# A change to a kernel

A Trainium2 kernel in Tile for eight cores. Each change is traced through the code before it is run; then its result is given, and at the end why.

## The inputs

From the reference program:

~~~python
kernel_name = 'mk_decoder_preln_d1_seqx_r4_195fe3'
~~~

The reference program's inputs, by name, type and shape, before any split over the cores:

~~~text
x: bfloat16 [16, 128, 1024]
ctx_4096: bfloat16 [16, 128, 1024]
L0_attn_Wq: bfloat16 [1024, 1024]
L0_attn_Wk: bfloat16 [1024, 256]
L0_attn_Wv: bfloat16 [1024, 256]
L0_attn_Wo: bfloat16 [1024, 1024]
L0_ffn_W_res: bfloat16 [16, 1024]
L0_ffn_W_pre: bfloat16 [4, 1024]
L0_ffn_W_post: bfloat16 [4, 1024]
L0_ffn_H_res_base: bfloat16 [4, 4]
L0_ffn_H_pre_base: bfloat16 [4]
L0_ffn_H_post_base: bfloat16 [4]
L0_ffn_gate: bfloat16 [1]
L0_ffn_W_branch: bfloat16 [256, 256]
~~~

## The kernel

This version passes the check below.

~~~python
import numpy as np
import ml_dtypes
from concourse import mybir
from concourse import replica_groups as rg
F32 = mybir.dt.float32
BF = mybir.dt.bfloat16
ALU = mybir.AluOpType
AF = mybir.ActivationFunctionType
X = mybir.AxisListType.X
NEG = -1.0e9
CORES = [list(range(8))]
SPLIT = 40
def input_shard_spec():
    s = (("core_a", "core_b", "hbm"), None, None)
    return {"x": s, "ctx_4096": s}
def _consts():
    n = 128
    t = np.arange(n)
    I = np.eye(n)
    def fwd(freqs, even):
        m = np.zeros((n, n))
        ang = 2 * np.pi * np.outer(t, freqs) / n
        m[:, :64] = np.cos(ang)
        m[:, 64:] = -np.sin(ang)
        if even:
            m[:, 64] = (-1.0) ** t
        return m
    fe = np.arange(64)
    fo = np.arange(64) + 0.5
    Fe, Fo = fwd(fe, True), fwd(fo, False)
    def inv(freqs, even, conj_first, scale):
        g1 = np.zeros((n, n))
        g2 = np.zeros((n, n))
        ang = 2 * np.pi * np.outer(freqs, t) / n
        c, s = np.cos(ang) * 2 / n, np.sin(ang) * 2 / n
        g1[:64], g1[64:] = c, c
        sgn = 1.0 if conj_first else -1.0
        g2[:64], g2[64:] = sgn * s, -sgn * s
        if even:
            g1[0] = 1.0 / n
            g1[64] = (-1.0) ** t / n
            g2[0] = 0
            g2[64] = 0
        return g1 * scale, g2 * scale
    G1, G2 = inv(fe, True, True, 1.0)
    Ge1, Ge2 = inv(fe, True, False, 0.5)
    Go1, Go2 = inv(fo, False, False, 0.5)
    D = I.copy()
    D[127, :] -= 1.0
    sel = np.zeros((n, n))
    sel[127, :] = 1.0
    invf = 1.0 / (500000.0 ** (np.arange(0, 32, 2) / 32.0))
    ang = np.outer(t, invf)
    cos = np.concatenate([np.cos(ang)] * 2, axis=1)
    sin = np.concatenate([-np.sin(ang), np.sin(ang)], axis=1)
    mN = np.where(t[None, :] > t[:, None], NEG, 0.0)
    def rep4(m):
        c = np.zeros((n, 4, n))
        for rho in range(4):
            for a in range(4):
                c[32 * rho : 32 * rho + 32, a] = m[32 * a : 32 * a + 32]
        return c.reshape(n, 4 * n)
    first = dict(ident=I, cos=cos, sin=sin)
    second = dict(mC=rep4(mN), mCT=rep4(mN.T), DFe=D @ Fe, DFo=D @ Fo, Fe=Fe, Fo=Fo, G1=G1, G2=G2, Ge1=Ge1, Ge2=Ge2, Go1=Go1, Go2=Go2, sel=sel)
    return first, second
def kernel(tc, ins, outs):
    nc = tc.nc
    V, S, T, G = nc.vector, nc.scalar, nc.tensor, nc.gpsimd
    out = outs[0]
    first, second = _consts()
    pools = []
    def bfarr(d):
        return np.concatenate([d[k] for k in d], axis=1).astype(ml_dtypes.bfloat16)
    import contextlib
    with contextlib.ExitStack() as es:
        cp = es.enter_context(tc.sbuf_pool(name="cp", bufs=1))
        wk = es.enter_context(tc.sbuf_pool(name="wk", bufs=2))
        w8 = es.enter_context(tc.sbuf_pool(name="w8", bufs=8))
        w4 = es.enter_context(tc.sbuf_pool(name="w4", bufs=4))
        big = es.enter_context(tc.sbuf_pool(name="big", bufs=1))
        wqp = es.enter_context(tc.sbuf_pool(name="wqp", bufs=2))
        psB = es.enter_context(tc.psum_pool(name="psB", bufs=1))
        NB = 8
        slots = [0.0] * NB
        sid = {}
        now = [0.0]
        def pb(dt=F32):
            w = 512 if dt == F32 else 1024
            k = min((s, i) for i, s in enumerate(slots) if s is not None)[1]
            t = psB.tile([128, w], dt, name="pb", tag="pb%d" % k)
            sid[id(t)] = (k, t)
            slots[k] = None
            return t
        def rel(t):
            slots[sid.pop(id(t))[0]] = now[0]
        def mm(o, l, r, start, stop, **kw):
            T.matmul(o, l, r, start=start, stop=stop, skip_group_check=True, **kw)
        S.preload_act_table_set("natural_log_exp_and_others")
        eps = cp.tile([128, 2], F32, name="eps")
        V.memset(eps[:, 0:1], 1e-5)
        V.memset(eps[:, 1:2], 1e-5 * 1.1920929e-07)
        wz = cp.tile([128, 512], BF, name="wz")
        V.memset(wz[:], 1.0)
        x = cp.tile([128, 2, 1024], BF, name="x")
        for b in range(2):
            nc.sync.dma_start(x[:, b], ins["x"][b])
        cst1 = cp.tile([128, sum(v.shape[1] for v in first.values())], BF, name="cst1")
        c1 = nc.inline_tensor(bfarr(first), name="cst_first")
        G.dma_start(cst1[:], c1[:, :])
        cst2 = cp.tile([128, sum(v.shape[1] for v in second.values())], BF, name="cst2")
        c2 = nc.inline_tensor(bfarr(second), name="cst_second")
        C = {}
        for tl, dd in ((cst1, first), (cst2, second)):
            o = 0
            for k, v in dd.items():
                C[k] = tl[:, o : o + v.shape[1]]
                o += v.shape[1]
        ident = C["ident"]
        wkv = cp.tile([128, 8, 512], BF, name="wkv")
        nc.sync.dma_start(wkv[:, :, 0:256], ins["L0_attn_Wk"][:, :].rearrange("(a p) n -> p a n", p=128))
        nc.sync.dma_start(wkv[:, :, 256:512], ins["L0_attn_Wv"][:, :].rearrange("(a p) n -> p a n", p=128))
        wqv = ins["L0_attn_Wq"][:, :].rearrange("(a p) n -> p a n", p=128)
        wqs = [wqp.tile([128, 8, 512], BF, name="wq") for h in range(2)]
        for h in range(2):
            for a in range(2):
                nc.sync.dma_start(wqs[h][:, 4 * a : 4 * a + 4], wqv[:, 4 * a : 4 * a + 4, 512 * h : 512 * h + 512])
        nc.sync.dma_start(cst2[:], c2[:, :])
        ctx = cp.tile([128, 2, 1024], BF, name="ctx")
        for b in range(2):
            nc.sync.dma_start(ctx[:, b], ins["ctx_4096"][b])
        wo = big.tile([128, 8, 1024], BF, name="wo", offset=0)
        wov = ins["L0_attn_Wo"][:, :].rearrange("(a p) n -> p a n", p=128)
        for a in range(2):
            nc.sync.dma_start(wo[:, 4 * a : 4 * a + 4], wov[:, 4 * a : 4 * a + 4])
        wb = cp.tile([128, 2, 256], BF, name="wb")
        nc.sync.dma_start(wb[:], ins["L0_ffn_W_branch"][:, :].rearrange("(a p) n -> p a n", p=128))
        wc = cp.tile([24, 1024], BF, name="wc")
        nc.sync.dma_start(wc[0:16], ins["L0_ffn_W_res"][:, :])
        nc.sync.dma_start(wc[16:20], ins["L0_ffn_W_pre"][:, :])
        nc.sync.dma_start(wc[20:24], ins["L0_ffn_W_post"][:, :])
        base = cp.tile([128, 25], BF, name="base")
        nc.sync.dma_start(base[:, 0:16], ins["L0_ffn_H_res_base"][:, :].flatten().partition_broadcast(128))
        nc.sync.dma_start(base[:, 16:20], ins["L0_ffn_H_pre_base"][:].partition_broadcast(128))
        nc.sync.dma_start(base[:, 20:24], ins["L0_ffn_H_post_base"][:].partition_broadcast(128))
        nc.sync.dma_start(base[:, 24:25], ins["L0_ffn_gate"][:].partition_broadcast(128))
        vO = cp.tile([128, 2, 8, 40], BF, name="vO")
        G.memset(vO[:], 1.0)
        warm = pb()
        for _ in range(12):
            mm(warm[:], wz[:, 0:128], wz[:], True, True)
        rel(warm)
        def ln_fin_t(st, tag):
            yield "V", 81, 130
            mv = wk.tile([128, 2], F32, name="mv" + tag)
            V.bn_aggr(mv[:], st[:])
            yield "S", 188, 130
            lv = wk.tile([128, 1], F32, name="lv" + tag)
            S.activation(lv[:], mv[:, 1:2], AF.Ln, bias=eps[:, 0:1])
            yield "S", 94, 150
            rs = wk.tile([128, 1], F32, name="rs" + tag)
            S.activation(rs[:], lv[:], AF.Exp, scale=-0.5)
            yield "V", 70, 130
            nmr = wk.tile([128, 1], F32, name="nmr" + tag)
            V.scalar_tensor_tensor(nmr[:], mv[:, 0:1], -1.0, rs[:], ALU.mult, ALU.mult)
            return mv, rs, nmr
        xT = cp.tile([128, 8, 2, 128], BF, name="xT")
        def ln1(b):
            st = wk.tile([128, 2, 6], F32, name="st")
            for h in range(2):
                V.bn_stats(st[:, h], x[:, b, 512 * h : 512 * h + 512])
                yield
            mv, rs, nmr = yield from ln_fin_t(st, "1")
            yield
            xh = wk.tile([128, 1024], BF, name="xh", tag="xh")
            V.tensor_scalar(xh[:], x[:, b], rs[:], nmr[:], ALU.mult, ALU.add)
            yield xh
        lns = [ln1(0), ln1(1)]
        xhs = []
        for b, n in ((0, 6), (1, 1), (0, 2), (1, 7)):
            for _ in range(n):
                r = next(lns[b])
                if r is not None and not isinstance(r, tuple):
                    xhs.append(r)
        for b in range(2):
            xh = xhs[b]
            pt = pb(BF)
            for k in range(8):
                T.transpose(pt[:, 128 * k : 128 * k + 128], xh[:, 128 * k : 128 * k + 128], ident)
            p3 = pt[:].rearrange("p (k t) -> p k t", k=8)
            S.copy(xT[:, 0:4, b], p3[:, 0:4])
            V.tensor_copy(xT[:, 4:8, b], p3[:, 4:8])
            rel(pt)
        qT = cp.tile([128, 8, 256], BF, name="qT")
        kT = cp.tile([128, 2, 256], BF, name="kT")
        def rope(q, n):
            t = w4.tile([128, 2, 512], BF, name="rt", tag="ta")
            w = 16 * n
            h3 = lambda ap: ap.rearrange("p (h d) -> p h d", d=32)
            q3, t1, t2 = h3(q), h3(t[:, 0, 0 : 32 * n]), h3(t[:, 1, 0 : 32 * n])
            cb = C["cos"].unsqueeze(1).to_broadcast([128, n, 32])
            sb = C["sin"].unsqueeze(1).to_broadcast([128, n, 32])
            yield "V", (66 + w) / 0.96, 0
            V.tensor_tensor(t1, q3, cb, op=ALU.mult)
            yield "V", (66 + w / 2) / 0.96, 0
            V.tensor_tensor(t2[:, :, 0:16], q3[:, :, 16:32], sb[:, :, 0:16], op=ALU.mult)
            yield "V", (66 + w / 2) / 0.96, 200
            V.tensor_tensor(t2[:, :, 16:32], q3[:, :, 0:16], sb[:, :, 16:32], op=ALU.mult)
            return t
        def proj(b, w):
            for h in range(2):
                yield "P", 1052, 0, 1 - h
                if h == 0:
                    p = pb()
                for a in range(4 * h, 4 * h + 4):
                    mm(p[:], xT[:, a, b], w[:, a], a == 0, a == 7)
            return p
        def t_kv(b):
            bs = slice(128 * b, 128 * b + 128)
            p = yield from proj(b, wkv)
            yield "S", 265, 150
            kn = w4.tile([128, 512], BF, name="kn", tag="tq")
            S.copy(kn[:, 0:256], p[:, 0:256])
            yield "S", 265, 0
            S.copy(vO[:, b, :, 0:32], p[:, 256:512].rearrange("p (g d) -> p g d", g=8))
            rel(p)
            t = yield from rope(kn[:, 0:256], 8)
            yield "P", 270, 0, 1
            pr = pb()
            for h in range(2):
                for i in range(2):
                    mm(pr[:, 128 * h : 128 * h + 128], t[:, i, 128 * h : 128 * h + 128], ident, i == 0, i == 1)
            yield "S", 265, 200
            S.copy(kT[:, :, bs], pr[:, 0:256].rearrange("p (h t) -> p h t", h=2))
            rel(pr)
        def t_q(b, hf):
            bs = slice(128 * b, 128 * b + 128)
            p = yield from proj(b, wqs[hf])
            yield "S", 480, 150
            qn = w4.tile([128, 512], BF, name="qn", tag="tq")
            S.copy(qn[:].rearrange("p (j r d) -> p j r d", j=4, r=4), p[:].rearrange("p (r j d) -> p j r d", j=4, r=4))
            rel(p)
            t = yield from rope(qn[:], 16)
            yield "P", 540, 0, 1
            pr = pb()
            for j in range(4):
                for i in range(2):
                    mm(pr[:, 128 * j : 128 * j + 128], t[:, i, 128 * j : 128 * j + 128], ident, i == 0, i == 1)
            yield "S", 480, 200
            S.copy(qT[:, 4 * hf : 4 * hf + 4, bs], pr[:].rearrange("p (j t) -> p j t", j=4))
            rel(pr)
        wcT = cp.tile([128, 8, 24], BF, name="wcT")
        g1 = cp.tile([128, 4], F32, name="g1")
        csum = cp.tile([128, 24], F32, name="csum")
        gi = cp.tile([128, 16], F32, name="gi")
        omg = cp.tile([128, 1], F32, name="omg")
        def t_wc():
            yield "P", 300, 0, 1
            pw = pb(BF)
            for k in range(8):
                T.transpose(pw[:, 24 * k : 24 * k + 24], wc[0:24, 128 * k : 128 * k + 128], ident[0:24, 0:24])
            yield "S", 210, 150
            S.copy(wcT[:], pw[:, 0:192].rearrange("p (k n) -> p k n", k=8))
            rel(pw)
            yield "P", 200, 0, 1
            ps = pb()
            for k in range(8):
                mm(ps[:, 0:24], wz[:, 0:128], wcT[:, k], k == 0, k == 7)
            yield "S", 80, 150
            S.copy(csum[:], ps[:, 0:24])
            rel(ps)
            yield "V", 70, 130
            G.memset(gi[:], 0.0)
            V.tensor_scalar(g1[:, 0:1], base[:, 24:25], -80.0, None, ALU.max)
            yield "S", 94, 150
            S.activation(g1[:, 1:2], g1[:, 0:1], AF.Exp, scale=-1.0)
            yield "V", 70, 130
            V.tensor_scalar(g1[:, 2:3], g1[:, 1:2], 1.0, None, ALU.add)
            yield "V", 75, 130
            V.reciprocal(g1[:, 3:4], g1[:, 2:3])
            yield "V", 70, 130
            V.tensor_scalar(omg[:], g1[:, 3:4], -1.0, 1.0, ALU.mult, ALU.add)
            yield "V", 70, 130
            V.tensor_copy(gi[:, 0:16:5], omg[:].to_broadcast([128, 4]))
        SC = 1.0 / np.sqrt(32.0)
        x1s, Hs = {}, {}
        nms = []
        for k in range(2):
            nm = cp.tile([128, 4, 4, 32], BF, name="negm%d" % k)
            G.memset(nm[:], 0.0)
            nms.append(nm)
        cxT = {b: wk.tile([128, 8, 128], BF, name="ctxT") for b in range(2)}
        def t_att(b, hf):
            bs = slice(128 * b, 128 * b + 128)
            ctxT = cxT[b]
            cx = w4.tile([128, 512], BF, name="cx", tag="tc")
            negm = nms[hf]
            PTs, pcs, pt = {}, {}, []
            def red(r):
                V.tensor_reduce(negm[:].rearrange("p b r c -> p (b r c)")[:, 32 * r : 32 * r + 388 : 129], pn[r][:].rearrange("p (j k) -> p j k", j=4), axis=X, op=ALU.max, negate=True)
                rel(pn[r])
            def ex(r):
                if r % 2 == 0:
                    PTs[r // 2] = w4.tile([128, 1024], BF, name="PT")
                S.activation(PTs[r // 2][:, 512 * (r % 2) : 512 * (r % 2) + 512], pt[r][:], AF.Exp, scale=SC)
                rel(pt[r])
            def av(rp):
                yield "P", 460, 0, 1
                pcs[rp] = pb()
                for ri in range(2):
                    r = 2 * rp + ri
                    for j in range(4):
                        o = 33 * (4 * ri + j)
                        c = 512 * ri + 128 * j
                        mm(pcs[rp][:, o : o + 33], PTs[rp][:, c : c + 128], vO[:, b, 4 * hf + r, 0:33], True, True)
                pc3 = pcs[rp][:, 0:264].rearrange("p (e d) -> p e d", e=8)
                yield "V", 120, 130
                r8 = w4.tile([128, 8], F32, name="r8")
                V.reciprocal(r8[:], pc3[:, :, 32])
                c0 = 256 * rp
                yield "V", 335, 200
                V.tensor_tensor(cx[:, c0 : c0 + 256].rearrange("p (e d) -> p e d", e=8), pc3[:, :, 0:32], r8[:].unsqueeze(2).to_broadcast([128, 8, 32]), op=ALU.mult)
                rel(pcs[rp])
            yield "P", 750, 0, 4
            pn = [pb() for r in range(4)]
            for a in range(4):
                for r in range(4):
                    rs = slice(32 * r, 32 * r + 32)
                    mm(pn[r][32 * a : 32 * a + 32].rearrange("p (j k) -> p j k", j=4), ident[rs, rs], C["mC"][rs, 128 * a : 128 * a + 128].unsqueeze(1).to_broadcast([32, 4, 128]), True, False, tile_position=(32 * r, 32 * a))
            for j in range(4):
                for r in range(4):
                    rs = slice(32 * r, 32 * r + 32)
                    mm(pn[r][:, 128 * j : 128 * j + 128], qT[rs, 4 * hf + j, bs], kT[rs, hf, bs], False, j == 3, tile_position=(32 * r, 0))
            yield "mark", "nat%d%d" % (b, hf)
            for r in range(4):
                yield "V", 598, 200 if r == 3 else 0
                red(r)
            yield "P", 270, 0, 1
            tn = pb()
            for j in range(4):
                mm(tn[:, 128 * j : 128 * j + 128], negm[:, j].rearrange("p r c -> p (r c)"), ident, True, True)
            yield "S", 480, -400
            nT = w4.tile([128, 512], BF, name="nT", tag="te")
            S.copy(nT[:], tn[:])
            now[0] += 400
            rel(tn)
            yield "P", 800, 0, 4
            for r in range(4):
                pt.append(pb())
            for a in range(4):
                for r in range(4):
                    rs = slice(32 * r, 32 * r + 32)
                    mm(pt[r][32 * a : 32 * a + 32].rearrange("p (j q) -> p j q", j=4), ident[rs, rs], C["mCT"][rs, 128 * a : 128 * a + 128].unsqueeze(1).to_broadcast([32, 4, 128]), True, False, tile_position=(32 * r, 32 * a))
            for r in range(4):
                rs = slice(32 * r, 32 * r + 32)
                mm(pt[r][:].rearrange("p (j q) -> p j q", j=4), kT[rs, hf, bs], qT[rs, 4 * hf : 4 * hf + 4, bs], False, False, tile_position=(32 * r, 0))
            yield "P", 300, 0
            for r in range(4):
                rs = slice(32 * r, 32 * r + 32)
                mm(pt[r][:], wz[rs, 0:128], nT[rs], False, True, tile_position=(32 * r, 0))
            yield "S", 480, 0
            ex(0)
            yield "S", 480, 0
            ex(1)
            yield "join", "/kv%d" % b
            yield "spawn", "a", av(0), 200
            yield "S", 480, 0
            ex(2)
            yield "S", 480, 0
            ex(3)
            yield "spawn", "b", av(1), 200
            yield "join", "a"
            yield "join", "b"
            yield "P", 240, 0, 1
            tp = pb(BF)
            for k in range(4):
                T.transpose(tp[:, 128 * k : 128 * k + 128], cx[:, 128 * k : 128 * k + 128], ident)
            yield "S", 480, 200
            S.copy(ctxT[:, 4 * hf : 4 * hf + 4].rearrange("p a q -> p (a q)"), tp[:, 0:512])
            rel(tp)
        def t_wo(b):
            ctxT = cxT[b]
            x1 = wk.tile([128, 1024], BF, name="x1")
            st = wk.tile([128, 2, 6], F32, name="st")
            for h in range(2):
                sl = slice(512 * h, 512 * h + 512)
                for half in range(2):
                    yield "P", 1060 + 260 * (1 - half), 0, 1 - half
                    if half == 0:
                        px = pb()
                        mm(px[:], ident, x[:, b, sl], True, False)
                    for m in range(4 * half, 4 * half + 4):
                        mm(px[:], ctxT[:, m], wo[:, m, sl], False, m == 7)
                yield "S", 480, 150
                S.copy(x1[:, sl], px[:])
                rel(px)
                yield "V", 602, 130
                V.bn_stats(st[:, h], x1[:, sl])
            mv, rs, nmr = yield from ln_fin_t(st, "2")
            yield "V", 320, 200
            x2h = wk.tile([128, 1024], BF, name="x2h")
            V.tensor_scalar(x2h[:], x1[:], rs[:], nmr[:], ALU.mult, ALU.add)
            x1s[b] = (x1, x2h)
        Vs = {}
        Vsp = [cp.tile([128, 2, 2, 1024], BF, name="Vsp%d" % b) for b in range(2)]
        for b in range(2):
            for h in range(2):
                for i, nm in enumerate(("Fe", "Fo")):
                    Vs[nm, b, h] = Vsp[b][:, i, 0, 512 * h : 512 * h + 512]
                    Vs[nm + "2", b, h] = Vsp[b][:, i, :, 512 * h : 512 * h + 512]
        def t_ctx(b):
            for h in range(2):
                for nm in ("Fe", "Fo"):
                    yield "P", 263, 0, 1
                    p = pb()
                    mm(p[:], C["D" + nm], ctx[:, b, 512 * h : 512 * h + 512], True, True)
                    yield "S", 480, 0
                    S.copy(Vs[nm, b, h], p[:])
                    rel(p)
            yield "D", 0, 3200
            nc.sync.dma_start(Vsp[b][0:64, :, 1], Vsp[b][64:128, :, 0])
            nc.sync.dma_start(Vsp[b][64:128, :, 1], Vsp[b][0:64, :, 0])
        def t_xat(b, h):
            x1, x2h = x1s[b]
            sl = slice(512 * h, 512 * h + 512)
            yield "P", 263, 0, 1
            p = pb()
            mm(p[:], C["Fe"], x2h[:, sl], True, True)
            yield "S", 480, 150
            qf = w4.tile([128, 512], BF, name="qf", tag="tq")
            S.copy(qf[:], p[:])
            rel(p)
            yield "V", 602, 200
            A = w4.tile([128, 2, 512], BF, name="A", tag="ta")
            V.tensor_tensor(A[:], qf[:].unsqueeze(1).to_broadcast([128, 2, 512]), Vs["Fe2", b, h], op=ALU.mult)
            yield "P", 600, 0, 1
            p = pb()
            for c in range(4):
                cs = slice(128 * c, 128 * c + 128)
                mm(p[:, cs], A[:, 0, cs], C["G1"], True, False)
                mm(p[:, cs], A[:, 1, cs], C["G2"], False, True)
            yield "S", 480, 150
            co = w4.tile([128, 4, 128], F32, name="co")
            S.copy(co[:].rearrange("p c l -> p (c l)"), p[:])
            rel(p)
            T9 = w4.tile([128, 4, 9], F32, name="T9")
            R = w4.tile([128, 4, 128], F32, name="R")
            for c in range(4):
                yield "V", 205, 0
                V.max(T9[:, c, 0:8], co[:, c])
            for c in range(4):
                yield "V", 205, 130 if c == 3 else 0
                V.match_replace(R[:, c], T9[:, c, 0:8], co[:, c], -3.0e38)
            yield "V", 602, 130
            V.tensor_reduce(T9[:, :, 8], R[:], axis=X, op=ALU.max)
            d9 = w4.tile([128, 4, 9], F32, name="d9")
            yield "V", 110, 130
            V.tensor_tensor(d9[:], T9[:], T9[:, :, 0:1].to_broadcast([128, 4, 9]), op=ALU.subtract)
            M = w4.tile([128, 4, 128], BF, name="M", tag="tm")
            E = w4.tile([128, 4, 128], BF, name="E", tag="te")
            def mask():
                yield "V", 602, 130
                V.tensor_tensor(M[:], co[:], T9[:, :, 8:9].to_broadcast([128, 4, 128]), op=ALU.is_ge)
            yield "spawn", "m", mask(), 300
            yield "S", 125, 150
            e9 = w4.tile([128, 4, 9], F32, name="e9")
            S.activation(e9[:], d9[:], AF.Exp)
            yield "V", 106, 150
            s9 = w4.tile([128, 4], F32, name="s9")
            V.tensor_reduce(s9[:], e9[:], axis=X, op=ALU.add)
            yield "S", 97, 150
            l9 = w4.tile([128, 4], F32, name="l9")
            S.activation(l9[:], s9[:], AF.Ln)
            yield "V", 73, 150
            nb = w4.tile([128, 4], F32, name="nb")
            V.scalar_tensor_tensor(nb[:], T9[:, :, 0], -1.0, l9[:], ALU.mult, ALU.subtract)
            for c in range(4):
                yield "S", 293, 150 if c == 3 else 0
                S.activation(E[:, c], co[:, c], AF.Exp, bias=nb[:, c : c + 1])
            yield "join", "m"
            yield "V", 335, 200
            W = w4.tile([128, 4, 128], BF, name="W", tag="tw")
            V.tensor_tensor(W[:], E[:], M[:], op=ALU.mult)
            yield "P", 240, 0, 1
            pt = pb(BF)
            for c in range(4):
                T.transpose(pt[:, 128 * c : 128 * c + 128], W[:, c], ident)
            yield "S", 480, 200
            WT = w4.tile([128, 512], BF, name="WT", tag="tc")
            S.copy(WT[:], pt[:, 0:512])
            rel(pt)
            yield "P", 530, 0, 2
            ps = []
            for f in ("e", "o"):
                p = pb()
                mm(p[:], C["F" + f], WT[:], True, True)
                ps.append(p)
            prs = {}
            def prod(fi, f):
                yield "S", 480, 150
                wf = w4.tile([128, 512], BF, name="wf", tag="tq")
                S.copy(wf[:], ps[fi][:])
                rel(ps[fi])
                yield "V", 602, 200
                prs[f] = w4.tile([128, 2, 512], BF, name="pr", tag="ta")
                V.tensor_tensor(prs[f][:], wf[:].unsqueeze(1).to_broadcast([128, 2, 512]), Vs["F" + f + "2", b, h], op=ALU.mult)
            yield "spawn", "e", prod(0, "e"), 0
            yield "spawn", "o", prod(1, "o"), 0
            yield "join", "e"
            yield "P", 1050, 0, 1
            px = pb()
            mm(px[:], C["sel"], ctx[:, b, sl], True, False)
            mm(px[:], ident, x1[:, sl], False, False)
            for i in (1, 2):
                mm(px[:], C["Ge%d" % i], prs["e"][:, i - 1], False, False)
            yield "join", "o"
            yield "P", 530, 0
            for i in (1, 2):
                mm(px[:], C["Go%d" % i], prs["o"][:, i - 1], False, i == 2)
            if (b, "x2") not in Hs:
                Hs[b, "x2"] = wk.tile([128, 1024], BF, name="x2", tag="xh")
                Hs[b, "st"] = wk.tile([128, 2, 6], F32, name="st")
            yield "S", 480, 150
            S.copy(Hs[b, "x2"][:, sl], px[:])
            rel(px)
            if (b, "x2T") not in Hs:
                Hs[b, "x2T"] = wk.tile([128, 1024], BF, name="x2T", bufs=2)
            x2T = Hs[b, "x2T"]
            def tr():
                yield "P", 240, 0, 1
                pt = pb(BF)
                for k in range(4):
                    T.transpose(pt[:, 128 * k : 128 * k + 128], Hs[b, "x2"][:, 512 * h + 128 * k : 512 * h + 128 * k + 128], ident)
                yield "S", 480, 200
                S.copy(x2T[:, sl], pt[:, 0:512])
                rel(pt)
            yield "spawn", "t", tr(), 0
            yield "V", 602, 130
            V.bn_stats(Hs[b, "st"][:, h], Hs[b, "x2"][:, sl])
            yield "join", "t"
        def t_ffa(b):
            x2 = Hs[b, "x2"]
            x2T = Hs[b, "x2T"]
            kk = wk.tile([128, 2, 4, 4], F32, name="kk")
            G.memset(kk[:], 0.0)
            mv = wk.tile([128, 2], F32, name="mv3")
            yield "V", 81, 130
            V.bn_aggr(mv[:], Hs[b, "st"][:])
            al = wk.tile([128, 4], F32, name="al")
            yield "S", 188, 130
            S.activation(al[:, 0:1], mv[:, 1:2], AF.Ln, bias=eps[:, 1:2], scale=1.0 + 1.1920929e-07)
            yield "S", 94, 150
            S.activation(al[:, 1:2], al[:, 0:1], AF.Exp, scale=-0.5)
            yield "P", 300, 0, 1
            pl = pb()
            for k in range(8):
                mm(pl[:, 0:24], x2T[:, 128 * k : 128 * k + 128], wcT[:, k], k == 0, k == 7)
            yield "V", 70, 130
            V.scalar_tensor_tensor(al[:, 2:3], mv[:, 0:1], -1.0, al[:, 1:2], ALU.mult, ALU.mult)
            L0 = wk.tile([128, 24], F32, name="L0")
            yield "V", 90, 130
            V.scalar_tensor_tensor(L0[:], csum[:], al[:, 2:3], base[:, 0:24], ALU.mult, ALU.add)
            L = wk.tile([128, 24], F32, name="L")
            yield "V", 90, 130
            V.scalar_tensor_tensor(L[:], pl[:, 0:24], al[:, 1:2], L0[:], ALU.mult, ALU.add)
            rel(pl)
            Hs[b, "L"] = (L, mv)
            yield "mark", "L%d" % b
            L4 = L[:, 0:16].rearrange("p (i j) -> p i j", i=4)
            rm = wk.tile([128, 4], F32, name="rm")
            yield "V", 85, 130
            V.tensor_reduce(rm[:], L4, axis=X, op=ALU.max)
            Z1 = wk.tile([128, 4, 4], F32, name="Z1")
            yield "V", 85, 130
            V.tensor_tensor(Z1[:], L4, rm[:].unsqueeze(2).to_broadcast([128, 4, 4]), op=ALU.subtract)
            cm = wk.tile([128, 4], F32, name="cm")
            yield "V", 85, 130
            V.tensor_reduce(cm[:], Z1[:].rearrange("p i j -> p j i"), axis=X, op=ALU.max)
            W = wk.tile([128, 4, 4], F32, name="Wz")
            yield "V", 85, 130
            V.scalar_tensor_tensor(W[:], cm[:].unsqueeze(1).to_broadcast([128, 4, 4]), -3.7, Z1[:], ALU.add, ALU.max)
            WT = W[:].rearrange("p i j -> p j i")
            dd = wk.tile([128, 2, 4, 3], F32, name="dd")
            yield "V", 85, 0
            V.tensor_tensor(dd[:, 0], W[:, :, 0:3], W[:, :, 1:4], op=ALU.subtract)
            yield "V", 85, 130
            V.tensor_tensor(dd[:, 1], WT[:, :, 0:3], WT[:, :, 1:4], op=ALU.subtract)
            vr = wk.tile([128, 4, 4], F32, name="vr")
            yield "S", 107, -107
            S.activation(vr[:], W[:, 3].unsqueeze(1).to_broadcast([128, 4, 4]), AF.Exp, scale=10.0)
            de = wk.tile([128, 2, 4, 3], F32, name="de")
            yield "V", 91, 130
            V.tensor_tensor(de[:], dd[:], dd[:, :, 3:4].to_broadcast([128, 2, 4, 3]), op=ALU.subtract)
            yield "S", 113, 150
            S.activation(kk[:, :, :, 1:4], de[:], AF.Exp, scale=10.0)
            Hs[b] = dict(W=W, kr=kk[:, 0], kc=kk[:, 1], vr=vr)
        def t_pp(b):
            x2 = Hs[b, "x2"]
            L, mv = Hs[b, "L"]
            lv = wk.tile([128, 1], F32, name="lv3")
            yield "S", 188, 130
            S.activation(lv[:], mv[:, 1:2], AF.Ln, bias=eps[:, 0:1])
            rs = wk.tile([128, 1], F32, name="rs3")
            yield "S", 94, 150
            S.activation(rs[:], lv[:], AF.Exp, scale=-0.5)
            nmr = wk.tile([128, 1], F32, name="nmr3")
            yield "V", 70, 130
            V.scalar_tensor_tensor(nmr[:], mv[:, 0:1], -1.0, rs[:], ALU.mult, ALU.mult)
            x3 = wk.tile([128, 1024], BF, name="x3")
            for h in range(2):
                yield "S", 670, 200
                S.activation(x3[:, 512 * h : 512 * h + 512], x2[:, 512 * h : 512 * h + 512], AF.Identity, scale=rs[:], bias=nmr[:])
            L2 = L[:, 16:24].rearrange("p (i j) -> p i j", i=2)
            rm = wk.tile([128, 2], F32, name="rm2")
            yield "V", 80, 130
            V.tensor_reduce(rm[:], L2, axis=X, op=ALU.max)
            Z = wk.tile([128, 2, 4], F32, name="Z2")
            yield "V", 80, 130
            V.tensor_tensor(Z[:], L2, rm[:].unsqueeze(2).to_broadcast([128, 2, 4]), op=ALU.subtract)
            E = wk.tile([128, 2, 4], F32, name="E2")
            yield "S", 100, 150
            S.activation(E[:], Z[:], AF.Exp)
            r1 = wk.tile([128, 2], F32, name="r1")
            yield "V", 80, 130
            V.tensor_reduce(r1[:], E[:], axis=X, op=ALU.add)
            r2 = wk.tile([128, 2], F32, name="r2")
            yield "V", 85, 130
            V.reciprocal(r2[:], r1[:])
            hpp = wk.tile([128, 8], F32, name="hpp")
            yield "V", 80, 130
            V.tensor_tensor(hpp[:].rearrange("p (i j) -> p i j", i=2), E[:], r2[:].unsqueeze(2).to_broadcast([128, 2, 4]), op=ALU.mult)
            W = Hs[b]["W"]
            A = wk.tile([128, 4, 4], F32, name="A1")
            yield "V", 85, 130
            V.tensor_tensor(A[:], W[:], W[:, 3:4].to_broadcast([128, 4, 4]), op=ALU.subtract)
            B = wk.tile([128, 4, 4], F32, name="B1")
            yield "V", 85, 130
            V.tensor_tensor(B[:], A[:], A[:, :, 3:4].to_broadcast([128, 4, 4]), op=ALU.subtract)
            Pe = wk.tile([128, 4, 4], F32, name="Pe")
            yield "S", 107, 150
            S.activation(Pe[:], B[:], AF.Exp, scale=10.0)
            Pg = wk.tile([128, 4, 4], F32, name="Pg")
            yield "V", 85, 130
            V.tensor_scalar(Pg[:], Pe[:], g1[:, 3:4], None, ALU.mult)
            dpre = wk.tile([128, 4, 128], BF, name="dpre")
            dpost = wk.tile([128, 4, 128], BF, name="dpost")
            for n in range(4):
                yield "S", 293, 200
                S.activation(dpre[:, n], ident, AF.Copy, scale=hpp[:, n : n + 1])
            yield "P", 460, 0, 1
            pp = pb()
            for c in range(2):
                for n in range(4):
                    mm(pp[:, 128 * c : 128 * c + 128], x3[:, 256 * n + 128 * c : 256 * n + 128 * c + 128], dpre[:, n], n == 0, n == 3)
            for n in range(4):
                yield "S", 293, 200
                S.activation(dpost[:, n], ident, AF.Copy, scale=hpp[:, 4 + n : 5 + n])
            xp = wk.tile([128, 256], BF, name="xp")
            yield "S", 265, 200
            S.copy(xp[:], pp[:, 0:256])
            rel(pp)
            yield "P", 260, 0, 1
            py = pb()
            for c in range(2):
                mm(py[:, 0:256], xp[:, 128 * c : 128 * c + 128], wb[:, c], c == 0, c == 1)
            y = wk.tile([128, 256], BF, name="y")
            yield "S", 265, 200
            S.copy(y[:], py[:, 0:256])
            rel(py)
            Hs[b].update(x2=x2, x3=x3, y=y, dpost=dpost, Pg=Pg)
        def t_sink(b):
            kr, kc, v = Hs[b]["kr"], Hs[b]["kc"], Hs[b]["vr"]
            fl = "p i j -> p (i j)"
            def recip(d, s, it):
                sb = s[:, :, 3].unsqueeze(1).to_broadcast([128, 4, 4])
                if b == 0 and it >= SPLIT:
                    yield "V", 119, 0
                    V.reciprocal(d[:, 0:2], sb[:, 0:2])
                    yield "V", 119, 127
                    V.reciprocal(d[:, 2:4], sb[:, 2:4])
                else:
                    yield "V", 169, 127
                    V.reciprocal(d[:], sb)
            for it in range(50):
                s1 = wk.tile([128, 4, 4], F32, name="s1")
                yield "V", 82, 127
                V.tensor_tensor_scan(s1[:].rearrange(fl), kr.rearrange(fl), v[:].rearrange(fl), initial=0.0, op0=ALU.mult, op1=ALU.add)
                ur = wk.tile([128, 4, 4], F32, name="ur")
                yield from recip(ur, s1, it)
                s2 = wk.tile([128, 4, 4], F32, name="s2")
                yield "V", 82, 127
                V.tensor_tensor_scan(s2[:].rearrange(fl), kc.rearrange(fl), ur[:].rearrange(fl), initial=0.0, op0=ALU.mult, op1=ALU.add)
                if it == 49:
                    T1 = wk.tile([128, 4, 4], F32, name="T1")
                    yield "V", 85, 0
                    V.tensor_tensor(T1[:], Hs[b]["Pg"][:], ur[:, 0].unsqueeze(2).to_broadcast([128, 4, 4]), op=ALU.mult)
                v = wk.tile([128, 4, 4], F32, name="vn")
                yield from recip(v, s2, it)
                if b == 1 and it >= 44:
                    yield "spawn", "w%d" % it, warmup(v, it), 0
            H2 = wk.tile([128, 4, 4], F32, name="H2")
            yield "V", 85, 130
            V.tensor_tensor(H2[:], T1[:], v[:], op=ALU.mult)
            H3 = wk.tile([128, 16], F32, name="H3")
            yield "V", 85, 130
            V.tensor_tensor(H3[:], H2[:].rearrange("p i j -> p (i j)"), gi[:], op=ALU.add)
            Hs[b]["H3"] = H3
        wps = []
        def warmup(v, it):
            wu = wk.tile([128, 16], BF, name="wu")
            yield "S", 107, 150
            S.copy(wu[:], v[:].rearrange("p i j -> p (i j)"))
            yield "P", 860, 0, 0 if wps else 1
            if not wps:
                wps.append(pb())
            for _ in range(4):
                mm(wps[0][0:16, :], wu[:], wz[:], True, True)
            if it == 49:
                rel(wps[0])
        mine = {(b, i): cp.tile([128, 256], BF, name="mine%d%d" % (b, i)) for b in range(2) for i in range(4)}
        def t_base(b):
            x2, y, dpost = (Hs[b][k] for k in ("x2", "y", "dpost"))
            yield "P", 860, 0, 4
            Hs[b]["pos"] = [pb() for i in range(4)]
            for i in range(4):
                po = Hs[b]["pos"][i]
                mm(po[:, 0:256], ident, x2[:, 256 * i : 256 * i + 256], True, False)
                mm(po[:, 0:256], dpost[:, i], y[:], False, False)
        def t_ffb(b):
            x3, H3, pos = (Hs[b][k] for k in ("x3", "H3", "pos"))
            dgs = [w4.tile([128, 4, 128], BF, name="dg", tag="tm") for i in range(4)]
            def mix(i, ev, t):
                yield "P", 430, 0
                for j in range(4):
                    mm(pos[i][:, 0:256], dgs[i][:, j], x3[:, 256 * j : 256 * j + 256], False, j == 3)
                yield ev, t, 0
                (S.copy if ev == "S" else V.tensor_copy)(mine[b, i][:], pos[i][:, 0:256])
                rel(pos[i])
            def dga(i):
                for j in range(4):
                    yield "S", 293, 130 * (j == 3)
                    S.activation(dgs[i][:, j], ident, AF.Copy, scale=H3[:, 4 * i + j : 4 * i + j + 1])
                yield "spawn", "m", mix(i, "S", 265), 0
                yield "join", "m"
            yield "spawn", "a", dga(3), 0
            for i in range(3):
                for j in range(4):
                    yield "V", 105, 0
                    V.tensor_scalar(dgs[i][:, j], ident, H3[:, 4 * i + j : 4 * i + j + 1], None, ALU.mult)
                yield "spawn", "m%d" % i, mix(i, "SSV"[i], 265 if i < 2 else 331), 200
            for k in ("m0", "m1", "m2", "a"):
                yield "join", k
        every = big.tile([128, 8, 2, 1024], BF, name="every", offset=0)
        orr = out[:, :, :].rearrange("(r b) p n -> b p r n", b=2)
        ccs = []
        def t_send(b):
            yield "G", 100, 0
            if b == 0:
                ccs.append(es.enter_context(tc.collective(replica_groups=CORES, shared_outs=[every[:]], sems=6)))
            cc = ccs[0]
            for arm in tc.SwitchCoreId([mybir.EngineType.Pool, mybir.EngineType.SP], n=128):
                rank = arm.logical % 8
                dst = rg.logical_to_physical_core_id(arm.logical - rank, arm.node_id_4)
                peer = rg.CoreAddress.from_physical(dst)
                mask = rg.get_dma_mask_from_physical(arm.pa.phys, dst)
                n = sum(bin(rg.get_dma_mask_from_physical(rg.logical_to_physical_core_id(arm.logical - rank + r, arm.node_id_4), dst)).count("1") for r in range(8))
                for i in range(4):
                    sl = slice(256 * i, 256 * i + 256)
                    sem = cc.sems[i // 2] if b == 0 else cc.sems[2 + i]
                    cc.remote_dma(every[:, rank, b, sl], mine[b, i][:], remote_sem=sem, pid=peer.pnc, routing_id=peer.rid, dma_engine_mask=mask)
                    if rank == 0 and (b == 1 or i % 2 == 1):
                        if b == 0:
                            sl = slice(256 * i - 256, 256 * i + 256)
                        cc.wait_inc(sem, n * (2 - b), acquire=[every[:, :, b, sl]])
                        nc.sync.dma_start(orr[b][:, :, sl], every[:, :, b, sl])
        tasks, active, done = {}, [], {}
        free = {}
        seq = [0]
        def task(name, fn, args=(), deps=(), at=0, prio=50):
            tasks[name] = (fn, args, list(deps), at, prio)
        def start(name, gen, ready, prio):
            seq[0] += 1
            t = [ready, prio, seq[0], name, gen, None]
            active.append(t)
            advance(t)
        def jn(t, r):
            return r[1][1:] if r[1][0] == "/" else t[3] + "/" + r[1]
        def advance(t):
            r = next(t[4], None)
            while r is not None and r[0] in ("spawn", "join", "mark"):
                if r[0] == "spawn":
                    start(t[3] + "/" + r[1], r[2], t[0] + r[3], t[1])
                elif r[0] == "mark":
                    done[r[1]] = t[0]
                else:
                    k = jn(t, r)
                    if k not in done:
                        break
                    t[0] = max(t[0], done[k])
                r = next(t[4], None)
            t[5] = r
            if r is None:
                active.remove(t)
                done[t[3]] = t[0]
        task("wc", t_wc, at=28000, prio=40)
        for b in range(2):
            p = 20 * b
            task("kv%d" % b, t_kv, (b,), at=6800 + 2200 * b, prio=p)
            for hf in range(2):
                task("q%d%d" % (b, hf), t_q, (b, hf), at=9900 + 3200 * hf, prio=p + 1 + 2 * hf)
                task("att%d%d" % (b, hf), t_att, (b, hf), ["kv%d" % b, "q%d%d" % (b, hf)], 14000, p + 2 + 2 * hf)
            task("ctx%d" % b, t_ctx, (b,), at=16000 + 2000 * b, prio=p + 5)
            task("wo%d" % b, t_wo, (b,), ["att%d0" % b, "att%d1" % b], prio=p + 6)
            for h in range(2):
                task("xat%d%d" % (b, h), t_xat, (b, h), ["wo%d" % b, "ctx%d" % b], prio=p + 7 + h)
            task("ffa%d" % b, t_ffa, (b,), ["xat%d0" % b, "xat%d1" % b, "wc"], prio=p + 9)
            task("pp%d" % b, t_pp, (b,), ["ffa%d" % b], prio=80)
            task("base%d" % b, t_base, (b,), ["pp%d" % b, "sink0"] if b else ["pp0"], prio=81)
            task("sink%d" % b, t_sink, (b,), ["ffa%d" % b], prio=75 - 5 * b)
            task("ffb%d" % b, t_ffb, (b,), ["sink%d" % b, "base%d" % b], prio=60 + b)
            task("send%d" % b, t_send, (b,), ["ffb%d" % b], prio=90)
        log = []
        SLACK = 0
        while tasks or active:
            for name in list(tasks):
                fn, args, deps, at, prio = tasks[name]
                if all(d in done for d in deps):
                    del tasks[name]
                    start(name, fn(*args), max([at] + [done[d] for d in deps]), prio)
            cand, weak, again = [], [], False
            held = []
            for t in sorted(active, key=lambda t: (t[1], t[2])):
                r = t[5]
                if r[0] == "join":
                    if jn(t, r) in done:
                        t[0] = max(t[0], done[jn(t, r)])
                        advance(t)
                        again = True
                        break
                    continue
                st = max(t[0], free.get(r[0], 0))
                if len(r) > 3 and r[3]:
                    fs = sorted(s for s in slots if s is not None)
                    k = r[3] + sum(n for rt, n in held if rt <= st)
                    st0 = max(st, fs[r[3] - 1] if len(fs) >= r[3] else 1e18)
                    st = max(st, fs[k - 1] if len(fs) >= k else 1e18)
                    held.append((t[0], r[3]))
                    if st0 < 1e18:
                        weak.append((st0, t[1], t[2], t))
                if st < 1e18:
                    cand.append((st, t[1], t[2], t))
            if again:
                continue
            cand = cand or weak
            s1 = next((c[0] for c in cand if c[3][3] == "sink1"), None)
            if s1 is not None:
                cand = [c for c in cand if c[3][5][0] != "V" or c[3][3] == "sink1" or c[1] < 60 or not c[0] <= s1 < c[0] + c[3][5][1] - 46]
            c0 = min(cand, key=lambda c: c[0])
            st, _, _, t = min((c for c in cand if c[3][5][0] == c0[3][5][0] and c[0] <= c0[0] + SLACK), key=lambda c: (c[1], c[2]))
            r = t[5]
            free[r[0]] = st + r[1]
            t[0] = st + r[1] + r[2]
            now[0] = t[0]
            log.append((st, r[0], r[1], t[3]))
            advance(t)
~~~

## The check

Each version is built for the chip and then run in the instruction-level simulator with its race detector on. The run must end, and the outputs must be finite and agree with the reference within bounds. A version can fail by a data race, a semaphore race, a deadlock, NaN or inf, wrong values, a read of memory that it has not written, or a refusal by the build. The simulator fills memory that was never written with NaN and refuses most reads of bytes that still belong to an earlier tile. Tile gives a tile its slot at its first write; tiles of one tag take their slots in the order in which the code first writes them, while other ready work may be reordered; a deadlock over slots is found when the kernel is built. The race detector takes semaphore waits and drains, with what follows from them, as order. Queue order serves between TensorE's matmuls and transposes, except in the row-tile case below; on another engine it does not order a compute instruction's write after an earlier compute instruction's read, whatever the distance. It also counts as data races, when nothing orders them, two engines on one PSUM bank and 32-partition quadrant, reads included; two matmuls from different row tiles of one tiling mode into one bank and quadrant; and two Pool instructions in which different Q7 cores both read or both write the same 16 partitions, the cores being counted from each operand's start partition. A wait on an engine's compute instruction covers its earlier compute instructions. Most reads of SBUF or PSUM bytes last written under another tensor's name are refused, padding included.

## Change 1, to the kernel above

~~~diff
--- before.py
+++ after.py
@@ -695,7 +695,7 @@
                     V.tensor_tensor(T1[:], Hs[b]["Pg"][:], ur[:, 0].unsqueeze(2).to_broadcast([128, 4, 4]), op=ALU.mult)
                 v = wk.tile([128, 4, 4], F32, name="vn")
                 yield from recip(v, s2, it)
-                if b == 1 and it >= 44:
+                if b == 1 and it >= 43:
                     yield "spawn", "w%d" % it, warmup(v, it), 0
             H2 = wk.tile([128, 4, 4], F32, name="H2")
             yield "V", 85, 130
@@ -709,10 +709,10 @@
             wu = wk.tile([128, 16], BF, name="wu")
             yield "S", 107, 150
             S.copy(wu[:], v[:].rearrange("p i j -> p (i j)"))
-            yield "P", 860, 0, 0 if wps else 1
+            yield "P", 650, 0, 0 if wps else 1
             if not wps:
                 wps.append(pb())
-            for _ in range(4):
+            for _ in range(3 if it < 49 else 1):
                 mm(wps[0][0:16, :], wu[:], wz[:], True, True)
             if it == 49:
                 rel(wps[0])
@@ -735,20 +735,28 @@
                 yield ev, t, 0
                 (S.copy if ev == "S" else V.tensor_copy)(mine[b, i][:], pos[i][:, 0:256])
                 rel(pos[i])
-            def dga(i):
-                for j in range(4):
-                    yield "S", 293, 130 * (j == 3)
-                    S.activation(dgs[i][:, j], ident, AF.Copy, scale=H3[:, 4 * i + j : 4 * i + j + 1])
-                yield "spawn", "m", mix(i, "S", 265), 0
-                yield "join", "m"
-            yield "spawn", "a", dga(3), 0
-            for i in range(3):
-                for j in range(4):
-                    yield "V", 105, 0
-                    V.tensor_scalar(dgs[i][:, j], ident, H3[:, 4 * i + j : 4 * i + j + 1], None, ALU.mult)
-                yield "spawn", "m%d" % i, mix(i, "SSV"[i], 265 if i < 2 else 331), 200
-            for k in ("m0", "m1", "m2", "a"):
-                yield "join", k
+            def dg(e, ijs):
+                for i, j in ijs:
+                    yield e, dict(V=163, S=293, G=574)[e], 0
+                    s = H3[:, 4 * i + j : 4 * i + j + 1]
+                    if e == "S":
+                        S.activation(dgs[i][:, j], ident, AF.Copy, scale=s)
+                    else:
+                        (V if e == "V" else G).tensor_scalar(dgs[i][:, j], ident, s, None, ALU.mult)
+                    left[i] -= 1
+                    if left[i] == 0:
+                        yield "spawn", "m%d" % i, mix(i, "SSVS"[i] if b else "S", 331 if b and i == 2 else 265), 200
+                        yield "join", "m%d" % i
+            left = [4] * 4
+            ij = lambda i, js: [(i, j) for j in js]
+            if b == 0:
+                work = dict(S=ij(0, range(4)) + ij(1, range(4)) + ij(2, (2, 3)), G=ij(2, (0, 1)) + ij(3, range(4)))
+            else:
+                work = dict(V=ij(0, range(4)) + ij(1, range(4)) + ij(2, (3,)), S=ij(3, range(4)) + ij(2, (2,)), G=ij(2, (0, 1)))
+            for e in work:
+                yield "spawn", e, dg(e, work[e]), 0
+            for e in work:
+                yield "join", e
         every = big.tile([128, 8, 2, 1024], BF, name="every", offset=0)
         orr = out[:, :, :].rearrange("(r b) p n -> b p r n", b=2)
         ccs = []
~~~

### Trace

1. Hunks.
- Hunk 1: `warmup` is spawned from `it >= 43`, so seven times (43..49) instead of six. It touches `wu` (pool `wk`, 2 slots), `vn` and `wps[0]`.
- Hunk 2: the modelled cost goes from 860 to 650. Each warmup issues 3 matmuls into `wps[0][0:16, :]`, and 1 at `it == 49`.
- Hunk 3: `dga` and the V loop are replaced by `dg(e, ijs)`. The 16 blocks `dgs[i][:, j]` (tag `tm`, pool `w4`, 4 slots, `[128,4,128]` bf16) are spread over S and G (b=0) or V, S and G (b=1). `G.tensor_scalar` is new. The engine that evacuates `pos[i]` into `mine[b, i]` changes.

2. Warmup bank bookkeeping. At it=43 the second yield is evaluated with `wps` empty and asks for 1 bank, then `wps.append(pb())`.
- Can w44 also ask for a bank and allocate a second? `if not wps` guards the allocation, so at worst the scheduler reserves a bank it never takes.
- Is `rel(wps[0])` in w49 issued after the matmuls of w48? All warmups inherit sink1's priority (70). Their ready times rise with `it`, and ties fall to `seq`, so w43..w49 reach P in order.
- Every matmul has start=True, stop=True, and nothing reads the bank. Trip counts are 3,3,3,3,3,3,1.

3. Bank count with the earlier warmup. `base1` needs 4 banks and depends on `pp1` and `sink0`. `pos` of b=0 holds 4 banks until the `mix` steps of ffb0 release them. With `wps` holding 1, the demand is 4+1+4 = 9 > 8, so `base1` waits until one `rel(pos[i])` of ffb0 occurs. ffb0 needs no new bank (`mix` yields a 3-tuple), so it always progresses. The Python scheduler therefore cannot run out of candidates here.

4. `wu` and `vn` slots. `wu` of w43 takes slot 0, w44 slot 1, and w45 needs w43's matmuls finished, which depend only on w43's copy and the bank. `vn` has 2 slots shared by sink0 and sink1. The tile written at trip it is read by trip it+1's scan and by warmup's `S.copy`. The spawn occurs before the next `vn` write of that chain, so the S copy is ready at once while the chain needs three more V steps (about 700 modelled ns) before its next write. Tile derives the release from all accessors of the tile object, so a late copy only delays the release. A cycle would need S to wait on V work placed behind that `vn` write. The S work of `dg` for b=0 depends on `H3` of sink0, already issued earlier, and on PE `mix` steps that depend on S and G only. No cycle forms from the printed lines.

5. Coverage of `dgs`, b=0. S writes (0,0..3), (1,0..3), (2,2), (2,3). G writes (2,0), (2,1), (3,0..3). That is 10+6 = 16 blocks, each once. For b=1, V writes (0,*), (1,*), (2,3), which is 9; S writes (3,*), (2,2), which is 5; G writes (2,0), (2,1), which is 2. The total is 16. The scalar `H3[:, 4*i+j]` is unchanged, so values match the old blocks: identity times the per-partition scalar.

6. `left` and `mix` spawning. `left = [4]*4` is bound before any generator runs. The decrement follows the instruction issue, so `mix(i)` is traced only after all four writes of `dgs[i]` are traced, and Tile sees every read after its write. For b=0, G finishes (2,1) with `left[2] == 2`, and S later spawns m2 after (2,3). Join names are local, for example `ffb0/S/m0`, and match the spawn name. `"SSVS"[i] if b else "S"` yields S everywhere for b=0 and S,S,V,S for b=1. Each `pos[i]` bank has one evacuating engine, and `rel(pos[i])` runs once per i.

7. The `join` inside `dg`. A join blocks the generator until `mix` is done. When it resumes, `advance(t)` fetches the next yield, which loses no instruction, since the instruction follows an engine yield and not the join. The outer joins on "S", "G", "V" resolve to `ffb0/S` and so on, set in `done` when each generator ends.

8. Tag `tm` slots. ffb0 needs all 4 slots; the `M` tiles of `t_xat` are released well before. The first writes in ffb0 come in the order dgs[0] (S), dgs[2] (G), dgs[3] (G), dgs[1] (S) or close to it, with four tiles for four slots. ffb1's tiles need ffb0's `mix` matmuls to finish. ffb1 depends on `base1`, which needs at least one ffb0 release, and on sink1's 50 trips. ffb0's matmuls wait on nothing from ffb1, so ffb1's writes can always be served.

9. Is `G.tensor_scalar` legal? Its operands are `dgs[i][:, j]` (SBUF bf16), `ident` (SBUF bf16, written by the DMA into `cst1`) and `H3` column (SBUF fp32, written by V in `t_sink`). The Trainium skill, "GPSIMD Engine Reference", bars this engine from PSUM, and no operand here is in PSUM. It describes elementwise work on this engine as slow but available. On a pointer scalar with bf16 output on GpSimd the Trainium skill does not say.

10. Do two Pool instructions race between Q7 cores? The check counts cores from each operand's start partition. Every operand of the new instructions starts at partition 0 and spans 128, so core k reads and writes partitions 16k..16k+15 in each. Consecutive instructions (2,0), (2,1), (3,0) share `ident` and `H3` reads on the same cores and write disjoint columns. The neighbours `G.memset(kk)`, `G.memset(gi)`, `nms` and `vO` also start at partition 0. No different cores meet on one group of 16 partitions.

11. Neighbours on the Pool queue: the remote DMAs. `send0` depends on `ffb0`, so its Pool work is traced after all G writes of b=0. G's two writes for b=1 are traced either before or after send0's arm, and before send1. The `cc.wait_inc` on rank 0 for b=0 waits for peers' `mine[0, i]`, which depend on no b=1 work. A G write of b=1 queued ahead of send0 would wait only on local work such as sink1, which needs no peer. The internals of `tc.collective` and `SwitchCoreId` are not printed.

12. Removed block. `dga` and the V loop carried no explicit waits. Cross-engine writes into one `dgs[2]` tile touch disjoint 128-column ranges, and the PE reads are ordered by Tile's tracked dependencies. `mine[b, i]` is still written in full before `remote_dma` reads it. No new tile is allocated beyond one more `wu` trip.

13. Weighing. No certain fault was found. The riskiest new access is the GpSimd write into `dgs[2]` and `dgs[3]`. It is closed for order by `if left[i] == 0:` before the spawn of `mix`, and for Q7 cores by all operands starting at partition 0. Residual possibilities, in order of meeting, are a build refusal of the GpSimd form, then a slot deadlock from the shifted schedule. The forecast is a pass.

Verdict before the run: it passes the check (chance of passing: 80 in 100).

### Result

The version passed the check.

## Why change 1 passed

A near version read memory that it had not written, or went out of bounds:

~~~text
concourse.bass_interp.WorkerFailure: Worker process crashed during simulation: 8 (exit code 1)
Worker 8 raised RuntimeError: Attempt to read data for sbuf tensor mine01_234 (id: 47) accessed memory that's uninitialized
~~~

From that version to this one:

~~~diff
--- before.py
+++ after.py
@@ -746,6 +746,6 @@
                     left[i] -= 1
                     if left[i] == 0:
-                        yield "spawn", "m", mix(i, "SSVS"[i] if b else "S", 331 if b and i == 2 else 265), 200
-                        yield "join", "m"
+                        yield "spawn", "m%d" % i, mix(i, "SSVS"[i] if b else "S", 331 if b and i == 2 else 265), 200
+                        yield "join", "m%d" % i
             left = [4] * 4
             ij = lambda i, js: [(i, j) for j in js]
~~~

The most fragile place is the spawn-and-join pair inside `dg`. The kernel's own scheduler keys a spawned generator as `t[3] + "/" + r[1]`, and a join passes at once when that key is already in `done`. The old `dga` could use the bare name `"m"` because it spawned one `mix`. Now one generator spawns several: for b=0, `dg("S", ...)` issues the last block of i=0, i=1 and i=2 and so spawns three.

In the near version all three share the key `ffb0/S/m`. After the first `mix` ends the key is in `done`, so the later joins do not block. `dg` and then `t_ffb` end while `mix` generators are still active, `ffb0` is marked done, and `t_send(0)` can be traced before the copy into `mine[b, i]`. Tile tracks dependencies from each tile's access history, so a read traced before the write does not wait for it. The message names `mine01`, the target of `mix(1)`, the second spawn under that key. The message does not name the reader, but `cc.remote_dma(..., mine[b, i][:], ...)` is the only line of the kernel that reads `mine`.

The deciding rule comes from the code: `"m%d" % i` gives each `mix` its own key, so each join blocks until that copy is traced, and `send0` depends on `ffb0`. Chip behaviour: not run.

The trace in hindsight. Steps 6 and 7 decided it: step 6 matched the join name to the spawn name (`ffb0/S/m0`) without asking whether the keys were unique, and step 7 that the join blocks until `mix` is done. Step 12 asserted `mine[b, i]` is written before `remote_dma` without tying it to those names, and step 13 named the GpSimd write as riskiest, not this ordering. Step 11 is false where it says that `cc.wait_inc` waits for the peers: the call only declares the count and holds no engine, and the wait falls on this core's later access to the acquired range, here the `nc.sync.dma_start` out of `every`. Step 8 overstates that `base1` needs a release from ffb0: that holds only while the warmup bank is taken, as step 3 says, since 4+4 banks fit in 8. Recounts hold: 10+6 and 9+5+2 blocks, seven warmups, 4+1+4 banks. Step 9 left the GpSimd pointer-scalar form open, step 11 rested on unprinted collective internals, and step 8's write order was a guess. The pass settles build refusal and slot deadlock for this version.

To carry over. When a change makes one generator spawn several sub-tasks in a hand-written issue scheduler, check that each spawn and join key is unique, and follow the joins to the dependent task to confirm each write is traced before its read.
